# Two layers of cross-attention and top-two routed expert feed-forward

A Trainium2 kernel in raw Bass, and a series of changes to it. Each change is traced through the code, then its result is given.

Each layer runs an attention phase over 32 batches of 128 rows, in eight groups of four batches, and then an expert phase. The attention phase is a loop over steps: 128 units pass through `scores`, `maxima`, `shift`, `probs`, `turn` and `weighted` at fixed distances, while the `work` table adds loads, projections, norms and routing for other groups. Each engine has a `Queue`; a token becomes a semaphore wait only if it was handed over when the waiting instruction was added. `users` and `fresh` carry the tokens of a buffer's readers to its next writer, and the attention phase's `Ring`s do the same for PSUM banks. Some PSUM reads are put into `put_off` and queued one step later, and routed rows are scattered to DRAM for the expert phase.

## The inputs

The reference program's inputs, by name, type and shape:

~~~text
x: float32 [32, 128, 256]
ctx_1024: float32 [32, 128, 256]
mask_BxS2_ik0: int32 [32, 128]
g_xattn: float32 [2]
g_ffn: float32 [2]
L0_xattn_W_Q: float32 [256, 256]
L0_xattn_b_Q: float32 [256]
L0_xattn_W_K: float32 [256, 256]
L0_xattn_b_K: float32 [256]
L0_xattn_W_V: float32 [256, 256]
L0_xattn_b_V: float32 [256]
L0_xattn_W_O: float32 [256, 256]
L0_xattn_b_O: float32 [256]
L0_ffn_router_w: float32 [256, 8]
L0_ffn_router_b: float32 [8]
L0_ffn_W1: float32 [8, 256, 1024]
L0_ffn_b1: float32 [8, 1024]
L0_ffn_W2: float32 [8, 1024, 256]
L0_ffn_b2: float32 [8, 256]
L1_xattn_Wq: float32 [256, 256]
L1_xattn_Wk: float32 [256, 256]
L1_xattn_Wv: float32 [256, 256]
L1_ffn_router_w: float32 [8, 256]
L1_ffn_w_gate: float32 [8, 512, 256]
L1_ffn_w_up: float32 [8, 512, 256]
L1_ffn_w_down: float32 [8, 256, 512]
~~~

## The kernel

This version passes the check below. Parts that the changes do not touch are left out, as marked.

~~~python
from contextlib import ExitStack
import numpy as np
import concourse.bass as bass
from concourse import mybir
F32 = mybir.dt.float32
F32R = mybir.dt.float32r
I32 = mybir.dt.int32
U32 = mybir.dt.uint32
ACT = mybir.ActivationFunctionType
ALU = mybir.AluOpType
AX = mybir.AxisListType
B, S, D, NH, DK = 32, 128, 256, 16, 16
T = B * S
E = 8
F0, F1 = 1024, 512
G = 4
NG = B // G
TS = 256
REG = T + TS
NT = (2 * T - E) // TS + E
ROW = D + 2
W0N = 2 * F0 + 8 * D + 8
W1N = 2 * 2 * F1 + 4 * D
EPS = 1e-5
JIT = 0.02
MAGIC = 0x5F3759DF
NEG_L, NEG_R = 320000.0, 3125.0
NPB, NPT = 3, 3
SHIFT = ((0, 0, 0, 0), (0, 0, 0, 0))
C_ID, C_UT, C_ONE, C_CAUS = 0, 128, 256, 384
C_IOTA = 512
C_REG = C_IOTA + 32
C_LT = C_REG + 32
C_TILE = C_LT + 64
C_TOK = C_TILE + NT - E
C_PAD = C_TOK + 2 * B
NC_ = C_PAD + ROW
def constants():
# ... lines 39 to 43 left out
    c[:, C_CAUS:C_CAUS + 128] = np.where(p[None, :] > p[:, None], NEG_R, 0.0)
    c[:, C_IOTA:C_IOTA + 32] = np.tile(np.arange(E), G)
    c[:, C_REG:C_REG + 32] = np.tile(np.arange(E) * REG, G)
    c[:, C_LT:C_LT + 64] = (np.arange(E)[None, :] <= np.arange(E)[:, None]).reshape(-1)
    c[:, C_TILE:C_TILE + NT - E] = np.arange(NT - E)
    for k in range(2):
        for b in range(B):
            c[:, C_TOK + k * B + b] = k * T + b * S + p
    c[:, C_PAD + D] = 4 * T
    return c
class Tok:
    __slots__ = ("sem", "val", "used", "op")
    def __init__(self, sem=None, val=None):
        self.sem, self.val, self.used = sem, val, False
class Queue:
    def __init__(self, sem):
        self.sem, self.ops = sem, []
    def __call__(self, fn, *waits):
        tok = Tok(self.sem)
        self.add(fn, waits, tok)
        return tok
    def dma(self, fn, done, *waits):
        tok = done.next()
        self.add(fn, waits, tok)
        return tok
    def add(self, fn, waits, tok):
        flat = []
        for w in waits:
            flat += [x for x in w if x is not None] if isinstance(w, (list, tuple)) else ([] if w is None else [w])
        for w in flat:
            w.used = True
        self.ops.append((fn, flat, tok))
    def number(self):
        n = 0
        for _, _, tok in self.ops:
            if tok.sem is self.sem and tok.used:
                n += 1
                tok.val = n
    def play(self, eng):
        seen = {}
        for fn, waits, tok in self.ops:
            need = {}
            for w in waits:
                if w.val > need.get(w.sem.name, (0, None))[0]:
                    need[w.sem.name] = (w.val, w.sem)
            for name, (val, sem) in need.items():
                if val > seen.get(name, 0):
                    eng.wait_ge(sem, val)
                    seen[name] = val
            ins = fn(eng)
            if tok.sem is not self.sem:
                ins.then_inc(tok.sem, 16)
            elif tok.used:
                ins.then_inc(self.sem, 1)
class Done:
    def __init__(self, sem):
        self.sem, self.n = sem, 0
    def next(self):
        self.n += 16
        return Tok(self.sem, self.n)
class Ring:
    def __init__(self, bufs):
        self.bufs, self.last, self.i = bufs, [[] for _ in bufs], -1
    def take(self):
        self.i = (self.i + 1) % len(self.bufs)
        was = self.last[self.i]
        self.last[self.i] = []
        return self.bufs[self.i], was, self.last[self.i]
def program(nc, A):
    ctx = ExitStack()
    with ctx:
        def sb(name, shape, dt=F32):
            return ctx.enter_context(nc.sbuf_tensor(name, shape, dt))
        def sem(name):
            return ctx.enter_context(nc.semaphore(name))
        def done(name):
            return Done(sem(name))
        xs_d = nc.dram_tensor("xs_scr", (E * REG, ROW), F32, kind="Internal").ap()
        ys_d = nc.dram_tensor("ys_scr", (2 * T, D), F32, kind="Internal").ap()
        xs1_d = nc.dram_tensor("xs1_scr", (E * REG, ROW), F32, kind="Internal").ap()
        ys1_d = nc.dram_tensor("ys1_scr", (2 * T, D), F32, kind="Internal").ap()
        cst = sb("cst", [128, NC_])
        X = sb("X", [128, B, D])
        KXR = sb("KXR", [128, 2 * 4096], F32R)
        PTR = sb("PTR", [128, 4096], F32R)
        VA = sb("VA", [128, 3, 2, NH, 17])
        WR = sb("WR", [128, 4, 2, 2, D], F32R)
        QR = sb("QR", [128, 2, 2, 2, 512], F32R)
        U1 = sb("U1", [128, W0N])
        U2 = sb("U2", [128, W0N])
        U3 = sb("U3", [128, 4096])
        XR = sb("XR", [128, 2, G, ROW])
        OT = sb("OT", [128, 2, 2, 2, 128], F32R)
        U4 = sb("U4", [128, 4 * ROW + 4 * D])
        MK = sb("MK", [128, 2, G, 128], F32R)
        IR = sb("IR", [128, 128], F32R)
        rw = sb("rw", [128, 2, 2, E])
        rb = sb("rb", [128, E])
        bqk = sb("bqk", [128, 3, 2])
        bo = sb("bo", [128, D])
        gt = sb("gt", [128, 4])
        th = sb("th", [128, 4])
        xi = sb("xi", [128, 2, 2], I32)
        xg = sb("xg", [128, 2, 2])
        st6 = sb("st6", [128, 2, G, 6])
        mv = sb("mv", [128, 2, G, 2])
        rs = sb("rs", [128, 2, 4, G])
        rsi = sb("rsi", [128, 2, 2, G], I32)
        mx = sb("mx", [128, 4, 4])
        rec = sb("rec", [128, 2, NH])
        LG = sb("LG", [128, G, E])
        m8 = sb("m8", [128, G, 8])
        i8 = sb("i8", [128, G, 8], U32)
        i8f = sb("i8f", [128, 2, G])
        MM = sb("MM", [128, 2, G, E])
        SEL = sb("SEL", [128, G, E])
        rt = sb("rt", [128, 8, G, E])
        PX = sb("PX", [128, G, E])
        PM = sb("PM", [128, 2, G, E])
        PF = sb("PF", [128, 2, G])
        PI = sb("PI", [128, 2, 2, G], I32)
        GA = sb("GA", [128, 2, 2, B])
        CR = sb("CR", [128, B + 1, E])
        tl = sb("tl", [128, 4, E])
        tli = sb("tli", [128, 2, E], I32)
        tlm = sb("tlm", [128, E, E])
        tge = sb("tge", [128, NT - E, E])
        tv = sb("tv", [128, 4, NT - E])
        tvi = sb("tvi", [128, 2, NT - E], I32)
        pdi = sb("pdi", [128, E], I32)
        KX = KXR[:, :].rearrange("p (r z m h k) -> p r z m h k", r=2, z=2, m=2, h=8)
        KXF = KXR[:, :].bitcast(F32).rearrange("p (r n) -> p r n", r=2)
        XS = QR[:, 0, :, 0, :]
        WH = KXR[:, 0:4096]
        WL = KXR[:, 4096:8192]
        HH = PTR[:, 0:2048].rearrange("p (f n) -> p f n", f=8)
        HL = PTR[:, 2048:4096].rearrange("p (f n) -> p f n", f=8)
        XT = PTR[:, 0:2048].rearrange("p (z t n) -> p z t n", z=2, t=2)
        CT = PTR[:, 2048:4096].rearrange("p (z t n) -> p z t n", z=2, t=2)
        b2s = XR[:, :, :, :].rearrange("p k g d -> p (k g d)")[:, 3 * 2 * D:4 * 2 * D].rearrange("p (r d) -> p r d", r=2)
        WS = XR[:, :, :, :].rearrange("p k g d -> p (k g d)")[:, 0:4 * 2 * D].rearrange("p (w t n) -> p w t n", w=4, t=2)
        KT = U1[:, 0:4096].bitcast(F32R).rearrange("p (r b z m k) -> p r b z m k", r=2, b=G, z=2, m=2)
        LT = U2[:, 0:1024].rearrange("p (t n) -> p t n", t=2)
        XN = U2[:, 1024:2048].rearrange("p (g d) -> p g d", g=G)
        XR2 = U2[:, 2040:4104].rearrange("p (k g d) -> p k g d", k=2, g=G)
        CX = U2[:, 2048:4096].rearrange("p (r t n) -> p r t n", r=2, t=2)
        PB = U3[:, 0:NPB * 512].rearrange("p (r h k) -> p r h k", r=NPB, h=4)
        PT = U3[:, NPB * 512:(NPB + NPT) * 512].rearrange("p (r h k) -> p r h k", r=NPT, h=4)
        MI = U3[:, 3072:3584].bitcast(I32).rearrange("p (g k) -> p g k", g=G)
        MF = U3[:, 3584:4096].rearrange("p (g k) -> p g k", g=G)
        HB = U3[:, 0:4096].rearrange("p (r f n) -> p r f n", r=2, f=8)
        YF = [u[:, i * 2048:(i + 1) * 2048].rearrange("p (k g d) -> p k g d", k=2, g=G) for u in (U1, U2, U3) for i in range(2)]
        YL = U4[:, 0:8 * D].rearrange("p (r k d) -> p r k d", r=4, k=2)
        ON = U4[:, 4 * D:6 * D].rearrange("p (r d) -> p r d", r=2)
        xt = U4[:, 0:4 * ROW].rearrange("p (r a d) -> p r a d", r=2, a=2)
        yo = U4[:, 4 * ROW:4 * ROW + 4 * D].rearrange("p (r a d) -> p r a d", r=2, a=2)
        PS = [ctx.enter_context(nc.psum_tensor(f"ps{i}", [128, 512], F32)) for i in range(8)]
        pe, dve, act, pool = (Queue(sem(n)) for n in ("s_pe", "s_dve", "s_act", "s_pool"))
        sp = Queue(sem("s_sp"))
        ident = cst[:, C_ID:C_ID + 128]
        d_w = done("d_w")
        d_x = done("d_x")
        d_ctx = [done(f"d_ctx{i}") for i in range(2)]
        d_mi = done("d_mi")
        d_k = [done(f"d_k{i}") for i in range(2)]
        d_yf = [done(f"d_yf{i}") for i in range(6)]
        d_yl = [done(f"d_yl{i}") for i in range(4)]
        d_sc = [done(f"d_sc{i}") for i in range(2)]
        d_fw = [done(f"d_fw{i}") for i in range(2)]
        d_fx = [done(f"d_fx{i}") for i in range(2)]
        d_fy = [done(f"d_fy{i}") for i in range(2)]
        d_b2 = [done(f"d_b2{i}") for i in range(2)]
        d_pad = [done(f"d_pad{i}") for i in range(E)]
        d_w2 = done("d_w2")
        d_out = done("d_out")
        d_reg = done("d_reg")
        tw = []
        def load(dst, src, d=d_w):
            tw.append(sp.dma(lambda e: e.dma_start(dst, src), d))
        xin = A["x"].rearrange("b s d -> s b d")
        t_x = {}
        def load_x(g):
            t_x[g] = sp.dma(lambda e: e.dma_start(X[:, g * G:(g + 1) * G, :], xin[:, g * G:(g + 1) * G, :]), d_x)
        load_x(0)
        load(WS[:, :, :, :], A["w_qkvo"])
        load(cst[:, :], A["consts"])
        load(bqk[:, :, :], A["b_qkv"])
        load(gt[:, 0:2], A["g_xattn"].partition_broadcast(128))
        load(gt[:, 2:4], A["g_ffn"].partition_broadcast(128))
        load(bo[:, :], A["L0_xattn_b_O"].partition_broadcast(128))
        load(rw[:, :, :, :], A["rw"])
        load(rb[:, :], A["L0_ffn_router_b"].partition_broadcast(128))
        t_load = tw[-1]
        t_th = act(lambda e: e.activation(th[:, :], gt[:, :], ACT.Tanh), t_load)
        t_bq = dve(lambda e: e.tensor_scalar(bqk[:, 0, :], bqk[:, 0, :], -0.25, None, ALU.mult), t_load)
        t_ir = dve(lambda e: e.tensor_scalar(IR[:, :], ident, NEG_L, None, ALU.mult), t_load)
        t_kz = [pool(lambda e, r=r: e.memset(KXF[:, r], 0.0)) for r in range(2)]
        t_va = pool(lambda e: e.memset(VA[:, :, :, :, 16:17], 1.0))
        misc = Ring([PS[6], PS[7]])
        s_ring = Ring([PS[0], PS[1], PS[2]])
        pt_ring = Ring([PS[3], PS[4]])
        o_ring = Ring([PS[5]])
        def mm(out, lhsT, rhs, first, last):
            return lambda e: e.matmul(out, lhsT, rhs, start=first, stop=last)
        def halves(dst_h, dst_l, src, waits, waits_dst):
            th_ = act(lambda e: e.activation(dst_h, src, ACT.Copy), waits, waits_dst)
            return low(dst_h, dst_l, src, th_)
        def low(dst_h, dst_l, src, t_high, q=dve):
            return q(lambda e: e.tensor_tensor(dst_l, src, dst_h.bitcast(F32), ALU.subtract), t_high)
        def product(o, left, right, first, last, *waits):
            (wh, wl), (xh, xl) = left, right
            pe(mm(o, wh, xh, first, False), *waits)
            pe(mm(o, wh, xl, False, False))
            return pe(mm(o, wl, xh, False, last))
        last = {}
        def users(key):
            return last.setdefault(key, [])
        def fresh(key):
            was = last.get(key, [])
            last[key] = []
            return was
        def rsqrt_start(r, js, t_stats):
            v = rs[:, r, 0, js]
            t0 = dve(lambda e: e.tensor_scalar(v, mv[:, r, js, 1], EPS, None, ALU.add), t_stats, fresh(("rs", r, js.start)))
            t1 = dve(lambda e: e.tensor_scalar(rsi[:, r, 0, js], v.bitcast(I32), 1, None, ALU.arith_shift_right), t0)
            return dve(lambda e: e.tensor_scalar(rsi[:, r, 1, js], rsi[:, r, 0, js], -1.0, float(MAGIC), ALU.mult, ALU.add), t1)
# ... lines 270 to 278 left out
        def attention_phase(L, t_ysc, also):
# ... lines 280 to 306 left out
            def load_y(b):
                r = b % 2
                stage[("yl", b)] = sp.dma(lambda e: e.dma_start(
                    YL[:, r], ys_d.rearrange("(k b p) d -> p b k d", k=2, p=128)[:, b]), d_yl[r],
                    t_ysc, fresh(("yl", r)))
            def add_y(b):
                r = b % 2
                t1 = (pool if b >= G else dve)(lambda e: e.tensor_tensor(YL[:, r, 0], YL[:, r, 0], YL[:, r, 1], ALU.add), stage[("yl", b)])
                t2 = dve(lambda e: e.tensor_tensor(X[:, b], X[:, b], YL[:, r, 0], ALU.add), t1)
                users(("yl", r)).append(t2)
                t_xup[("in", b)] = t2
            def load_ctx(g):
                r = g % 2
                stage[("ctx", g)] = sp.dma(lambda e: e.dma_start(
                    CX[:, r], A["ctx_t"].rearrange("(t p) n -> p t n", p=128)[:, :, g * 512:(g + 1) * 512]), d_ctx[r], fresh(("cx", r)))
                if L == 1:
                    stage[("mi", g)] = sp.dma(lambda e: e.dma_start(
                        MI[:, :, :], A["mask_BxS2_ik0"][g * G:(g + 1) * G, :].rearrange("b s -> (b s)").partition_broadcast(128)
                        .rearrange("p (b s) -> p b s", b=G)), d_mi, fresh("mi"))
            def stats1(b):
                g, j = b // G, b % G
                t1 = dve(lambda e: e.bn_stats(st6[:, 0, j], X[:, b]), t_x[g] if L == 0 else t_xup[("in", b)], fresh(("st", 0, j)))
                stage[("st1", b)] = dve(lambda e: e.bn_aggr(mv[:, 0, j], st6[:, 0, j]), t1, fresh(("mv", 0, j)))
            def scale1(g):
                stage[("rs1", g)] = rsqrt_start(0, slice(0, G), [stage[("st1", g * G + j)] for j in range(G)])
            def steps1(g, n):
                stage[("rs1", g)] = rsqrt_steps(0, slice(0, G), stage[("rs1", g)], n, pool if g else dve)
            def norm1(g):
                tl_ = []
                wx = fresh("xn")
                for j in range(G):
                    b = g * G + j
                    tl_.append(dve(lambda e, b=b, j=j: e.tensor_scalar(XN[:, j], X[:, b], mv[:, 0, j, 0:1], rs[:, 0, 1, j:j + 1], ALU.subtract, ALU.mult),
                                   stage[("rs1", g)], wx))
                    users(("mv", 0, j)).append(tl_[-1])
                users(("rs", 0, 0)).extend(tl_)
                t_ln1[g] = tl_
            def mask(g):
                if L == 0:
                    return
# ... lines 347 to 352 left out
            def transposed(src, t, waits_src):
                bank, was, now = misc.take()
                for j in range(G):
                    tp = pe(lambda e, j=j: e.transpose(bank[:, j * 128:(j + 1) * 128], src[:, j, t * 128:(t + 1) * 128], ident),
                            waits_src, was, t_load)
                return bank, tp, now
# ... lines 359 to 362 left out
                def rest():
                    tl_ = low(XT[:, 0, t], XT[:, 1, t], bank[:, :], ta)
                    now.append(tl_)
                    stage.setdefault(("xt", g), []).append(tl_)
                put_off.append(rest)
            def prep_ct(g):
                r = g % 2
                ta = act(lambda e: e.activation(CT[:, 0], CX[:, r], ACT.Copy), stage[("ctx", g)], fresh("ct"))
                stage[("ct", g)] = low(CT[:, 0], CT[:, 1], CX[:, r], ta, pool if g else dve)
                users(("cx", r)).append(stage[("ct", g)])
            def proj(dh, dl, w, src, m, t_src, waits_dst, bias, into):
# ... lines 374 to 383 left out
                def rest():
                    if L == 0:
                        tl_ = dve(lambda e: e.scalar_tensor_tensor(dl, o, bias[:, m:m + 1], dh.bitcast(F32), ALU.add, ALU.subtract), ta)
                    else:
                        tl_ = low(dh, dl, o, ta)
                    now.append(tl_)
                    into.append(tl_)
                put_off.append(rest)
                return tp
            def prep_q(g, m):
                q = [QR[:, g % 2, z, m].rearrange("p (b k) -> p b k", b=G) for z in range(2)]
                tp = proj(*q, 0, XT, m, stage[("xt", g)], fresh(("qt", g % 2)), bqk[:, 0, :], t_q.setdefault(g, []))
                users("xt").append(tp)
            def prep_k(g, m):
                r = g % 2
                tp = proj(KT[:, r, :, 0, m], KT[:, r, :, 1, m], 1, CT, m, stage[("ct", g)], fresh(("kt", r)), bqk[:, 1, :],
                          stage.setdefault(("kt", g), []))
                users("ct").append(tp)
            def spread_k(b):
# ... lines 403 to 412 left out
                t_k[b] = tk
            def prep_v(g, h):
                v = (2 * g + h) % 3
                bank, was, now = misc.take()
# ... lines 417 to 426 left out
            def where(i):
                b = i // 4
                return b, b // G, b % G, (i // 2) % 2, i % 2
# ... lines 430 to 444 left out
            def maxima(i):
                bank, ts, now = t_s[i]
                r = i % 4
                t_m[i] = dve(lambda e: e.tensor_reduce(mx[:, r], bank[:, :].rearrange("p (h k) -> p h k", h=4), AX.X, ALU.min),
                             ts, fresh(("mx", r)))
# ... lines 450 to 470 left out
            def turn(i):
                pb = i % NPB
                bank, was, now = pt_ring.take()
                for h in range(4):
                    tp = pe(lambda e, h=h: e.transpose(bank[:, h * 128:(h + 1) * 128], PB[:, pb, h], ident), was, t_p[i])
                users(("pb", pb)).append(tp)
                t_pt[i] = (bank, tp, now)
            def turned(i):
                pr = i % NPT
                bank, tp, now = t_pt[i]
                t_pt[i] = act(lambda e: e.activation(PT[:, pr].rearrange("p h k -> p (h k)"), bank[:, :], ACT.Copy), tp, fresh(("pt", pr)))
                now.append(t_pt[i])
# ... lines 483 to 523 left out
                def rest():
                    stage[("ot", b)] = low(oh, ol, bank[:, 0:256], ta)
                    now.append(stage[("ot", b)])
# ... lines 527 to 536 left out
                def rest():
                    t_xup[b] = dve(lambda e: e.scalar_tensor_tensor(X[:, b], bank[:, 0:256], gate_x, X[:, b], ALU.mult, ALU.add), tp, stage[("xb", b)])
                    now.append(t_xup[b])
                put_off.append(rest)
            def stats2(b):
                j = b % G
                t1 = dve(lambda e: e.bn_stats(st6[:, 1, j], X[:, b]), t_xup[b], fresh(("st", 1, j)))
                stage[("st2", b)] = dve(lambda e: e.bn_aggr(mv[:, 1, j], st6[:, 1, j]), t1, fresh(("mv", 1, j)))
            def xr_(g):
                return (XR, "xr") if g < NG - 1 else (XR2, "xr2")
            def of(g, js):
                n = js.stop - js.start
                return slice(g * G + js.start, g * G + js.stop), n, (g, js.start)
            def scale2(g, js):
                bs, n, k = of(g, js)
                stage[("rs2", k)] = rsqrt_start(1, js, [stage[("st2", b)] for b in range(bs.start, bs.stop)])
            def steps2(g, js, n):
                k = of(g, js)[2]
                stage[("rs2", k)] = rsqrt_steps(1, js, stage[("rs2", k)], n, dve if g == NG - 1 else pool)
            def norm2(g, js):
                bs, n, k = of(g, js)
                tl_ = []
                wx = fresh(xr_(g)[1]) if js.start == 0 else []
                for j in range(js.start, js.stop):
                    tl_.append(dve(lambda e, j=j: e.tensor_scalar(
                        xr_(g)[0][:, 0, j, 0:D], X[:, g * G + j], mv[:, 1, j, 0:1], rs[:, 1, 1, j:j + 1], ALU.subtract, ALU.mult),
                        stage[("rs2", k)], wx))
                    users(("mv", 1, j)).append(tl_[-1])
                    users(("rs", 1, js.start)).append(tl_[-1])
                stage[("xr", k)] = tl_
                stage[("wx", k)] = wx
# ... lines 568 to 611 left out
                tf = dve(lambda e: e.tensor_copy(i8f[:, :, js].rearrange("p k g -> p g k"), i8[:, js, 0:2]), ti)
                io = cst[:, C_IOTA:C_IOTA + n * E].rearrange("p (g e) -> p g e", g=n)
                tk = [dve(lambda e, z=z: e.tensor_tensor(MM[:, z, js], io, i8f[:, z, js, None].to_broadcast([128, n, E]), ALU.is_equal),
                          tf, fresh(("mm", z)) if first_ else None) for z in range(2)]
                stage[("sel", k)] = dve(lambda e: e.tensor_tensor(SEL[:, js], MM[:, 0, js], MM[:, 1, js], ALU.add), tk, fresh("sel") if first_ else None)
                stage[("top", k)] = tm, tk
                users("lg").extend(ti)
            def gates(g, js):
                bs, n, key = of(g, js)
                t = stage[("lg", key)]
                tm, tk = stage[("top", key)]
                v1, v2 = m8[:, js, 0], m8[:, js, 1]
                w = fresh("rt") if js.start == 0 else None
                if L == 0:
                    a = rt[:, 0, js, 0]
                    t1 = dve(lambda e: e.tensor_tensor(a, v2, v1, ALU.subtract), tm, w)
                    stage[("gt", key)] = act(lambda e: e.activation(rt[:, 1, js, 0], a, ACT.Exp), t1)
                    return
                tneg = dve(lambda e: e.tensor_scalar(rt[:, 0, js], LG[:, js], -1.0, None, ALU.mult), t, w)
                tabs = dve(lambda e: e.tensor_tensor(rt[:, 0, js], LG[:, js], rt[:, 0, js], ALU.max), tneg)
                te = []
                for k in range(2):
                    vb = m8[:, js, k:k + 1].to_broadcast([128, n, E])
                    a, f, x_ = rt[:, 1 + 3 * k, js], rt[:, 2 + 3 * k, js], rt[:, 3 + 3 * k, js]
                    ta = dve(lambda e, a=a, vb=vb: e.tensor_tensor(a, LG[:, js], vb, ALU.subtract), tm, tabs)
                    tf1 = dve(lambda e, f=f, vb=vb: e.tensor_tensor(f, rt[:, 0, js], vb, ALU.max), tabs, tm)
                    tf2 = dve(lambda e, f=f: e.tensor_scalar(f, f, -JIT, None, ALU.mult), tf1)
                    tf3 = dve(lambda e, f=f, a=a: e.tensor_tensor(f, a, f, ALU.is_ge), tf2, ta)
                    ta2 = dve(lambda e, a=a: e.tensor_scalar(a, a, 0.0, None, ALU.min), tf3)
                    te.append(act(lambda e, a=a, x_=x_: e.activation(x_, a, ACT.Exp), ta2))
                    if k == 1:
                        tq = dve(lambda e, f=f: e.scalar_tensor_tensor(f, MM[:, 0, js], 0.0, f, ALU.is_equal, ALU.mult), tf3, tk)
                    users("lg").append(ta)
                stage[("gt", key)] = te, tq
            def gates2(g, js):
                gs, n, key = of(g, js)
                if L == 0:
                    t3 = dve(lambda e: e.tensor_scalar(rt[:, 2, js, 0], rt[:, 1, js, 0], 1.0, None, ALU.add), stage[("gt", key)])
                    t4 = dve(lambda e: e.reciprocal(GA[:, 0, 0, gs], rt[:, 2, js, 0]), t3)
                    t5 = dve(lambda e: e.tensor_tensor(GA[:, 0, 1, gs], GA[:, 0, 0, gs], rt[:, 1, js, 0], ALU.mult), t4)
                    users("rt").append(t5)
                    stage[("ga", key)] = [t4, t5]
                    return
                te, tq = stage[("gt", key)]
                for k in range(2):
                    f, x_ = rt[:, 2 + 3 * k, js], rt[:, 3 + 3 * k, js]
                    tg_ = dve(lambda e, f=f, x_=x_: e.tensor_tensor(x_, x_, f, ALU.mult), te[k], tq)
                    ts_ = dve(lambda e, x_=x_, k=k: e.tensor_reduce(rt[:, 7, js, k], x_, AX.X, ALU.add), tg_)
                    tr = dve(lambda e, k=k: e.reciprocal(GA[:, 1, k, gs], rt[:, 7, js, k]), ts_)
                    users("rt").append(tr)
                    stage.setdefault(("ga", key), []).append(tr)
            def rows2(g, js):
                gs, n, key = of(g, js)
                for k in range(2):
                    stage[("xr1", key)].append(dve(lambda e, k=k: e.tensor_scalar(
                        xr_(g)[0][:, k, js, D + 1:D + 2].rearrange("p g o -> p (g o)"), GA[:, L, k, gs], th[:, 2 + L:3 + L], None, ALU.mult),
                        stage[("ga", key)], stage[("wx", key)], t_th))
            def rank(g, js):
                bs, n, k = of(g, js)
                bank, was, now = misc.take()
                sv = SEL[:, js].rearrange("p g e -> p (g e)")
                pe(mm(bank[:, 0:n * E], cst[:, C_UT:C_UT + 128], sv, True, True), was, stage[("sel", k)])
                tp = pe(mm(bank[:, 32:32 + n * E], cst[:, C_ONE:C_ONE + 128], sv, True, True))
                users("sel").append(tp)
                stage[("rk", k)] = bank, now, tp
            def rank2(g, js):
                bs, n, k = of(g, js)
                bank, now, tp = stage[("rk", k)]
                tc = t_cr[-1]
                for j in range(n):
                    b = bs.start + j
                    tc = dve(lambda e, b=b, j=j: e.tensor_tensor(CR[:, b + 1], CR[:, b], bank[:, 32 + j * E:32 + (j + 1) * E], ALU.add), tp, tc)
                t_cr.append(tc)
                t1 = dve(lambda e: e.tensor_tensor(PX[:, js], bank[:, 0:n * E].rearrange("p (g e) -> p g e", g=n), CR[:, bs], ALU.add), tc)
                now.append(t1)
                t2 = dve(lambda e: e.tensor_tensor(PX[:, js], PX[:, js], cst[:, C_REG:C_REG + n * E].rearrange("p (g e) -> p g e", g=n), ALU.add), t1)
                t3 = [dve(lambda e, z=z: e.tensor_tensor(PM[:, z, js], MM[:, z, js], PX[:, js], ALU.mult), t2) for z in range(2)]
                users(("mm", 0)).append(t3[0])
                users(("mm", 1)).append(t3[1])
                t4 = dve(lambda e: e.tensor_reduce(PF[:, :, js], PM[:, :, js, :], AX.X, ALU.add), t3)
                r = g % 2
                stage[("pi", k)] = dve(lambda e: e.tensor_copy(PI[:, r, :, js], PF[:, :, js]), t4, fresh(("pi", r)) if js.start == 0 else None)
            def scatter(g, js, z, j):
                r, k = g % 2, of(g, js)[2]
                ts = pool.dma(lambda e: e.indirect_dma_start(
                    xsd, bass.IndirectOffsetOnAxis(ap=PI[:, r, z, j:j + 1], axis=0), xr_(g)[0][:, z, j, :], None),
                    d_sc[r], stage[("pi", k)], stage[("xr1", k)])
                if z == 1 and j == js.stop - 1:
                    users(xr_(g)[1]).append(ts)
                    users(("pi", r)).append(ts)
                    t_scat.append(ts)
            def free_xr2():
                users("xr2").extend(fresh(("cx", 0)) + fresh(("cx", 1)) + fresh("xn"))
            t_cr = [dve(lambda e: e.memset(CR[:, 0], 0.0))]
            NU = 4 * B
            work = {}
            def at(step, fn, *a, early=False):
                work.setdefault((step, early), []).append((fn, a))
            for g in range(NG):
                s0 = 16 * (g - 1)
                at(s0 - 4, load_ctx, g)
                if L == 0 and g:
                    at(s0 - 8, load_x, g)
                at(s0 - 2, prep_ct, g)
                at(s0 + 0, prep_k, g, 0)
                at(s0 + (2, 1)[L], prep_k, g, 1)
                for j in range(G):
                    b = g * G + j
                    at(4 * b - 8, spread_k, b)
                    if L == 1:
                        at(s0 - 5 + j, load_y, b)
                        at(s0 - 3 + j, add_y, b)
                    at(s0 - 2 + j, stats1, b)
                at(s0 + 2, scale1, g)
                at(s0 + 2, steps1, g, (0, 1))
                at(s0 + 3, steps1, g, (2,))
                at(s0 + 5, norm1, g)
                at(s0 + 5, mask, g)
                at(s0 + 6, prep_t, g, 0)
                at(s0 + 6, prep_t, g, 1)
                at(s0 + (8, 8)[L], prep_q, g, 0)
                at(s0 + (10, 10)[L], prep_q, g, 1)
                at(s0 + (12, 13)[L], prep_v, g, 0)
                at(s0 + (14, 14)[L], prep_v, g, 1)
                for j in range(G):
                    b = g * G + j
                    at(4 * b + 6, normal, b, early=True)
                    at(4 * b + 7, turn_o, b)
                    at(4 * b + 9, out_proj, b)
                    at(4 * b + 11, stats2, b)
                parts = [slice(0, G)] if g < NG - 1 else [slice(0, G - 1), slice(G - 1, G)]
                for js in parts:
                    e0 = 16 * g + 4 * js.stop + 8
                    e1, d = (e0 + 8, (2, 4, 5)) if g < NG - 2 else (e0 + 6, (1, 2, 3))
                    at(e0, scale2, g, js)
                    at(e0, steps2, g, js, (0, 1))
                    at(e0 + 1, steps2, g, js, (2,))
                    at(e0 + 3, norm2, g, js)
                    at(e0 + 4, copy2, g, js)
                    at(e0 + 4, logits, g, js, 0)
                    at(e0 + 5, logits, g, js, 1)
                    at(e1, logits2, g, js)
                    at(e1 + d[0], route, g, js)
                    at(e1 + d[0], gates, g, js)
                    at(e1 + d[1], rank, g, js)
                    at(e1 + d[1], gates2, g, js)
                    at(e1 + d[2], rows2, g, js)
                    at(e1 + d[2], rank2, g, js)
                    for n, (z, j) in enumerate([(z, j) for z in range(2) for j in range(js.start, js.stop)]):
                        at(e1 + d[2] + n // 2, scatter, g, js, z, j)
            at(16 * (NG - 1), free_xr2)
            at(1, out_bias)
            for step, fn in also:
                at(step, fn)
            first, end = min(k[0] for k in work), max(k[0] for k in work)
            def on(fn, i):
                if 0 <= i < NU:
                    fn(i)
            for s in range(first, end + 2):
                for fn, a in work.get((s, True), []):
                    fn(*a)
                todo, put_off[:] = put_off[:], []
                for fn in todo:
                    fn()
                on(maxima, s + 3)
                on(shift, s + 2)
                on(probs, s + 2)
                on(turn, s)
                on(turned, s)
                on(scores, s + 4)
                for fn, a in work.get((s, False), []):
                    fn(*a)
                on(weighted, s - 2)
            return t_scat[-2:], t_cr[-1], [t_xup[b] for b in range(B)]
        def pad_rows(L, t_cr):
            xsd = (xs_d, xs1_d)[L]
            t17 = dve(lambda e: e.tensor_tensor(tl[:, 3], CR[:, B], cst[:, C_REG:C_REG + E], ALU.add), t_cr)
            t18 = dve(lambda e: e.tensor_copy(pdi[:, :], tl[:, 3]), t17)
            pad = cst[:, C_PAD:C_PAD + ROW]
            def pads(x, q):
                def put(e):
                    v = e.value_load(pdi[0:1, x:x + 1], min_val=0, max_val=E * REG - TS)
                    return e.dma_start(xsd[bass.ds(v, TS), :].rearrange("(a p) d -> p a d", a=2),
                                       pad[:, None, :].to_broadcast([128, 2, ROW]))
                return q.dma(put, d_pad[x], t18, t_load)
            return pads
        def tile_list(t_cr):
            n = CR[:, B]
            t1 = dve(lambda e: e.tensor_scalar(tli[:, 0], n, float(TS - 1), None, ALU.add), t_cr)
            t2 = dve(lambda e: e.tensor_scalar(tli[:, 1], tli[:, 0], 8, None, ALU.arith_shift_right), t1)
            t3 = dve(lambda e: e.tensor_scalar(tl[:, 0], tli[:, 1], -1.0, 0.0, ALU.add, ALU.max), t2)
            lt = cst[:, C_LT:C_LT + 64].rearrange("p (a b) -> p a b", a=E)
            t4 = dve(lambda e: e.tensor_tensor(tlm[:, :, :], tl[:, 0:1, :].to_broadcast([128, E, E]), lt, ALU.mult), t3)
            t5 = dve(lambda e: e.tensor_reduce(tl[:, 1], tlm[:, :, :], AX.X, ALU.add), t4)
            t6 = dve(lambda e: e.tensor_scalar(tl[:, 2], tl[:, 1], -1.0, None, ALU.add), t5)
            ti = cst[:, C_TILE:C_TILE + NT - E]
            t7 = dve(lambda e: e.tensor_scalar(tv[:, 0], ti, tl[:, 2, E - 1:E], None, ALU.min), t6)
            t8 = dve(lambda e: e.tensor_tensor(tge[:, :, :], tv[:, 0, :, None].to_broadcast([128, NT - E, E]),
                                               tl[:, 1:2, :].to_broadcast([128, NT - E, E]), ALU.is_ge), t7)
            t9 = dve(lambda e: e.tensor_reduce(tv[:, 1], tge[:, :, :], AX.X, ALU.add), t8)
            t10 = dve(lambda e: e.tensor_tensor(tge[:, :, :], tge[:, :, :], tl[:, 0:1, :].to_broadcast([128, NT - E, E]), ALU.mult), t9)
            t11 = dve(lambda e: e.tensor_reduce(tv[:, 2], tge[:, :, :], AX.X, ALU.add), t10)
            t12 = dve(lambda e: e.tensor_tensor(tv[:, 3], tv[:, 0], tv[:, 2], ALU.subtract), t11)
            t13 = dve(lambda e: e.tensor_scalar(tv[:, 2], tv[:, 1], float(REG), float(TS), ALU.mult, ALU.add), t12)
            t14 = dve(lambda e: e.scalar_tensor_tensor(tv[:, 3], tv[:, 3], float(TS), tv[:, 2], ALU.mult, ALU.add), t13)
            t15 = dve(lambda e: e.tensor_copy(tvi[:, 0], tv[:, 1]), t14)
            t16 = dve(lambda e: e.tensor_copy(tvi[:, 1], tv[:, 3]), t15)
            return t16
        def moe_phase(L):
            xsd, ysd = (xs_d, xs1_d)[L], (ys_d, ys1_d)[L]
            WB = [U1, U2]
            WN = (W0N, W1N)[L]
            wsrc = A[("wpack0", "wpack1")[L]]
            NF = (8, 4)[L]
            O2 = (2 * F0, 4 * F1)[L]
            h_ring = Ring([PS[0], PS[1], PS[2], PS[3]])
            x_ring = Ring([PS[6], PS[7]])
            t_wt, t_xl, t_xT, t_b2, t_xi = {}, {}, {}, {}, {}
            t_ys = []
            t_up, t_dn = {}, {}
            up = (0, 1)
            NQ, FW = O2 // (F0, F1)[L], (F0, F1)[L] // 2
            dn = [(x, x + NF * D // 2) for x in (O2, O2 + NF * D // 2)]
            def fetch(i, t_tl, *waits):
                r = i % 2
                def w(e):
                    v = i if i < E else e.value_load(tvi[0:1, 0, i - E:i - E + 1], min_val=0, max_val=E - 1)
                    return e.dma_start(WB[r][:, 0:WN], wsrc[bass.ds(v, 1)].rearrange("e p n -> p (e n)"))
                t_wt[i] = [sp.dma(w, d_fw[r], t_tl if i >= E else None, fresh(("w", r)), *waits)]
            def fetch_x(i, t_tl, *waits):
                r = i % 2
                def xl(e):
                    v = i * REG if i < E else e.value_load(tvi[0:1, 1, i - E:i - E + 1], min_val=0, max_val=E * REG - TS)
                    return e.dma_start(xt[:, r], xsd[bass.ds(v, TS), :].rearrange("(a p) d -> p a d", a=2))
                t_xl[i] = sp.dma(xl, d_fx[r], t_tl if i >= E else None, fresh(("xtile", r)), *waits)
            def fetch_b2(i, t_tl, *waits):
                r = i % 2
                def w2(e):
                    v = i if i < E else e.value_load(tvi[0:1, 0, i - E:i - E + 1], min_val=0, max_val=E - 1)
                    return e.dma_start(b2s[:, r], A["L0_ffn_b2"][bass.ds(v, 1)].rearrange("e n -> (e n)").partition_broadcast(128))
                if L == 0:
                    t_b2[i] = sp.dma(w2, d_b2[r], t_tl if i >= E else None, fresh(("b2", r)), *waits)
            def split(i, part, waits):
                def of(w):
                    if part in up:
                        return w[:, 0:O2].rearrange("p (q f) -> p q f", q=NQ)[:, :, part * FW:(part + 1) * FW]
                    return w[:, part[0]:part[1]]
# ... lines 859 to 879 left out
            def up_parts(i, z, t, f):
                r = i % 2
                c = z * 2 * F1 + t * (F0, F1)[L] + f * 128
                return ((WH[:, c:c + 128], WL[:, c:c + 128]),
                        (XS[:, 0, t * 256:t * 256 + 256], XS[:, 1, t * 256:t * 256 + 256]))
# ... lines 885 to 923 left out
            def parts_of_h(r, f, t_h):
                w = t_down.get("last", t_first.get("hh"))
                th_ = dve(lambda e: e.tensor_copy(HH[:, f:f + 2], HB[:, r, f:f + 2]), t_h, w)
                tl_ = dve(lambda e: e.tensor_tensor(HL[:, f:f + 2], HB[:, r, f:f + 2], HH[:, f:f + 2].bitcast(F32), ALU.subtract), th_)
                users(("hb", r)).append(tl_)
                return tl_
# ... lines 930 to 962 left out
            def first_weights():
                fetch(0, None, fresh(("kt", 0)), fresh(("kt", 1)))
            def first_split(n):
                if n == 0:
                    t_first["kx"] = fresh(("kx", 0)) + fresh(("kx", 1))
                t_first.setdefault(parts[n][0], []).append(split(0, parts[n][1], t_first["kx"]))
# ... lines 969 to 998 left out
                    def half_way():
                        if i + 1 < NT:
                            t_up[i + 1].append(split(i + 1, 0, t_hid[i][0]))
# ... lines 1002 to 1017 left out
        def everything(*qs):
            out = []
            for q in qs:
                for _, _, tok in reversed(q.ops):
                    if tok.sem is q.sem:
                        out.append(tok)
                        break
            return out
# ... lines 1026 to 1063 left out
        def _(e):
            sp.play(e)
        @block.gpsimd
        def _(e):
            pool.play(e)
        @block.scalar
        def _(e):
            act.play(e)
            e.wait_ge(d_out.sem, d_out.n)
        @block.vector
        def _(e):
            dve.play(e)
        @block.tensor
        def _(e):
            pe.play(e)
def kernel(**inputs):
# ... lines 1080 to 1084 left out
    def rows(w):
        e, k, n = w.shape
        return w.reshape(e, k // 128, 128, n).transpose(0, 2, 1, 3).reshape(e, 128, -1)
    def flip(w):
        return w.transpose(0, 2, 1)
# ... lines 1090 to 1105 left out
    for n, a in data.items():
        a = _np.ascontiguousarray(a)
        arrays[f"in_{n}"] = a
        aps[n] = nc.dram_tensor(f"in_{n}", a.shape, _mybir.dt.from_np(a.dtype), kind="ExternalInput").ap()
    aps["out"] = nc.dram_tensor("out_0", (B, S, D), _mybir.dt.float32, kind="ExternalOutput").ap()
# ... lines 1111 to 1114 left out
~~~

## The check

Each version is built for the chip and then run in the instruction-level simulator with its race detector on. The run must end, and the outputs must be finite and agree with the reference within bounds. A version can fail by a data race (a PSUM bank conflict among them), a semaphore race, a deadlock, NaN or inf, wrong values, a read of memory that it has not written, or a refusal by the build. The simulator fills memory that was never written with NaN and refuses most reads of bytes that still belong to an earlier tile.

## Change 1, to the kernel above

~~~diff
--- before.py
+++ after.py
@@ -714,7 +714,7 @@
                     at(s0 - 8, load_x, g)
                 at(s0 - 2, prep_ct, g)
                 at(s0 + 0, prep_k, g, 0)
-                at(s0 + (2, 1)[L], prep_k, g, 1)
+                at(s0 + 2, prep_k, g, 1)
                 for j in range(G):
                     b = g * G + j
                     at(4 * b - 8, spread_k, b)
@@ -726,13 +726,13 @@
                 at(s0 + 2, steps1, g, (0, 1))
                 at(s0 + 3, steps1, g, (2,))
                 at(s0 + 5, norm1, g)
-                at(s0 + 5, mask, g)
+                at(s0 + 8, mask, g)
                 at(s0 + 6, prep_t, g, 0)
                 at(s0 + 6, prep_t, g, 1)
-                at(s0 + (8, 8)[L], prep_q, g, 0)
-                at(s0 + (10, 10)[L], prep_q, g, 1)
-                at(s0 + (12, 13)[L], prep_v, g, 0)
-                at(s0 + (14, 14)[L], prep_v, g, 1)
+                at(s0 + 8, prep_q, g, 0)
+                at(s0 + 10, prep_q, g, 1)
+                at(s0 + 12, prep_v, g, 0)
+                at(s0 + 14, prep_v, g, 1)
                 for j in range(G):
                     b = g * G + j
                     at(4 * b + 6, normal, b, early=True)
~~~

In layer 1 the change moves `prep_k(g, 1)` from `s0 + 1` to `s0 + 2`, `prep_v(g, 0)` from `s0 + 13` to `s0 + 12` and `mask` from `s0 + 5` to `s0 + 8`. Two things are to be checked: whether `MK` is written before the `scores` that use it are queued, and whether every reuse of a `misc` bank waits for the postponed reads of its previous user.

`on(scores, s + 4)` queues unit `i` in step `i - 4`. Group `g` begins with unit `16g`, so its first `scores` fall in step `s0 + 12`, ahead of that step's listed work. `mask` is called in step `s0 + 8`, four steps sooner. Its input `MI` is loaded by `load_ctx(g)` in step `s0 - 4` and refilled by `load_ctx(g + 1)` only in step `s0 + 12`. The write of group `g`'s mask to `MK` is queued before any reader of that mask.

`misc` has two banks, and every step queues the closures that the preceding step left in `put_off` before it runs its own list, apart from the `early` task `normal`. A postponed read can be absent from `was` only if one step takes three banks. Count every task that multiplies or transposes: `s0 + 2` has `prep_k(g, 1)` alone, and `s0 + 12` has `prep_v(g, 0)` and `logits` of group `g - 2`. Step `s0 + 13` has `out_proj` and `logits`, `s0` has `prep_k(g, 0)` and `logits2`, and `s0 + 6` has two `prep_t`. No step lists a third, so each reuse waits for those reads.

Verdict: it passes the check.

Result: the version passed the check.

## Change 2, on top of change 1

~~~diff
--- before.py
+++ after.py
@@ -726,7 +726,7 @@
                 at(s0 + 2, steps1, g, (0, 1))
                 at(s0 + 3, steps1, g, (2,))
                 at(s0 + 5, norm1, g)
-                at(s0 + 8, mask, g)
+                at(s0 + 5, mask, g)
                 at(s0 + 6, prep_t, g, 0)
                 at(s0 + 6, prep_t, g, 1)
                 at(s0 + 8, prep_q, g, 0)
~~~

The change queues `mask` at `s0 + 5` again instead of `s0 + 8`, and keeps the common `prep_k`, `prep_q` and `prep_v` steps for both layers. Two things are to be checked: whether `mask` reads `MI` only after the `d_mi` load of its own group has landed, and whether the half of `MK` that it writes has no pending reader among the earlier `scores`.

`load_ctx(g)` queues the `MI` load in step `s0 - 4` and stores its token in `stage[("mi", g)]`; each load adds 16 to `d_mi`. `mask` for that group is called nine steps later, in step `s0 + 5`, so the token is there to wait for. `load_ctx(g + 1)` comes in step `s0 + 12`, seven steps after `mask`, and collects `fresh("mi")` only then. `MI` is assigned to group `g` throughout that interval, and `mask` falls inside it.

`MK` is declared `[128, 2, G, 128]`, two halves of one group each, so groups two apart share a half. `on(scores, s + 4)` queues unit `i` in step `i - 4`. The 16 units of group `g - 2` therefore reach PE in steps `s0 - 20` to `s0 - 5`, and all their tokens exist ten steps before `mask`. Their `maxima`, which wait for `ts`, stand on `dve` by step `s0 - 4`. The `scores` of group `g - 1`, in steps `s0 - 4` to `s0 + 11`, use the other half, and those of group `g` start at `s0 + 12`. No earlier reader of the written half is still to be queued.

Verdict: it passes the check.

Result: the version passed the check.

## Change 3, to the kernel above

~~~diff
--- before.py
+++ after.py
@@ -731,8 +731,8 @@
                 at(s0 + 6, prep_t, g, 1)
                 at(s0 + (8, 8)[L], prep_q, g, 0)
                 at(s0 + (10, 10)[L], prep_q, g, 1)
-                at(s0 + (12, 13)[L], prep_v, g, 0)
-                at(s0 + (14, 14)[L], prep_v, g, 1)
+                at(s0 + (12, 14)[L], prep_v, g, 0)
+                at(s0 + (14, 15)[L], prep_v, g, 1)
                 for j in range(G):
                     b = g * G + j
                     at(4 * b + 6, normal, b, early=True)
~~~

In layer 1 the change queues `prep_v(g, 0)` at `s0 + 14` and `prep_v(g, 1)` at `s0 + 15`, each one step later than before. Two things are to be checked: whether `CT` still holds group `g` at each `prep_v` of that group, given `prep_ct(g + 1)`, and whether both `VA` slots are written before the `weighted` units that read them are queued.

`prep_ct(g + 1)` is listed at `16g - 2`, that is `s0 + 14`. `prep_v(g, 0)` is listed for the same step, but `at` appends in the order of `for g in range(NG)`, so group `g`'s entry runs first and still finds its own `CT`. `prep_v(g, 1)` is in step `s0 + 15`. `prep_ct(g + 1)` takes `fresh("ct")` in step `s0 + 14`, and `Queue.add` flattens the list there; the youngest matmuls it can hold are those of `prep_v(g, 0)`.

In layer 1 with `g = 0`, ACT may start `ACT.Copy` into `CT[:, 0]` once group 1's context has landed and PE has passed `prep_v(0, 0)`. PE goes on to `prep_v(0, 1)` and reads the same columns of `PTR`. The Trainium skill, in its architecture overview, says engines synchronize only through semaphores, and ACT waits on none that covers these reads.

For `VA`, the first `weighted` units of the two halves are `16g` and `16g + 8`, queued in steps `s0 + 18` and `s0 + 26`, after both `prep_v` calls. `VA` holds; the overwrite of `CT` is the race.

Verdict: it fails with a data race.

Result: the version failed with a data race.

~~~text
RaceCondition: Single-core race (core 0)
WRITE(PTR) without proper synchronization with prior op READ(PTR) which is PE instruction #6222, but this WRITE is only synchronized with PE instructions through #6216.
Prior Instruction I-22915 :  PE Matmult out=[dt.float32@ps6_set:[[512, 128], [1, 256]]] in=[dt.float32r@WR_set+2560:[[4096, 128], [1, 256]], dt.float32r@PTR_set+2304:[[4096, 128], [1, 128]]] start_tensor_calc=False stop_tensor_calc=False tile_size=(128, 128) tile_position=(0, 0) 
Current Instruction I-8113 : ACT Activation wait:S[d_ctx1]>=80 out=[dt.float32r@PTR_set+2048:[[4096, 128], [1, 1024]]] in=[dt.float32@U2_set+3072:[[4104, 128], [1, 1024]], 0, 1, 0] func=ActivationFunctionType.Copy  update:S[s_act]++1
~~~

## Change 4, to the kernel above

~~~diff
--- before.py
+++ after.py
@@ -714,7 +714,7 @@
                     at(s0 - 8, load_x, g)
                 at(s0 - 2, prep_ct, g)
                 at(s0 + 0, prep_k, g, 0)
-                at(s0 + (2, 1)[L], prep_k, g, 1)
+                at(s0 + 2, prep_k, g, 1)
                 for j in range(G):
                     b = g * G + j
                     at(4 * b - 8, spread_k, b)
@@ -731,8 +731,8 @@
                 at(s0 + 6, prep_t, g, 1)
                 at(s0 + (8, 8)[L], prep_q, g, 0)
                 at(s0 + (10, 10)[L], prep_q, g, 1)
-                at(s0 + (12, 13)[L], prep_v, g, 0)
-                at(s0 + (14, 14)[L], prep_v, g, 1)
+                at(s0 + (12, 14)[L], prep_v, g, 0)
+                at(s0 + (14, 15)[L], prep_v, g, 1)
                 for j in range(G):
                     b = g * G + j
                     at(4 * b + 6, normal, b, early=True)
~~~

In layer 1 the change queues `prep_k(g, 1)` at `s0 + 2`, `prep_v(g, 0)` at `s0 + 14` and `prep_v(g, 1)` at `s0 + 15`, each one step later. Two things are to be checked: whether both halves of `KT` are written before `spread_k` reads them, and whether the last `prep_v` of group `g` is queued ahead of the `prep_ct(g + 1)` that refills `CT`.

`prep_k(g, 0)` is listed at `s0 + 0` and `prep_k(g, 1)` at `s0 + 2`. `proj` leaves the low half to a `rest` in `put_off`, which the next step queues, so both `into.append(tl_)` calls for `("kt", g)` have happened by step `s0 + 3`. The first `spread_k` of the group, `b = 4g`, is listed at `4 * b - 8`, which is `s0 + 8`. `KT` is complete in the queues five steps earlier.

`prep_ct(g + 1)` is listed at `16g - 2 = s0 + 14`. `prep_v(g, 0)` shares that step and was appended by the earlier pass of the group loop, so it runs first. The last one, `prep_v(g, 1)`, is in step `s0 + 15`. When `prep_ct(g + 1)` calls `fresh("ct")`, the tokens of those last matmuls do not exist, and the list is not extended afterwards.

For layer 1 and `g = 0`, ACT's copy into `CT[:, 0]` can begin as soon as `prep_v(0, 0)` is done and the context is there, while PE reads the same part of `PTR` for `prep_v(0, 1)`. That write has no wait on those reads.

Verdict: it fails with a data race.

Result: the version failed with a data race.

~~~text
RaceCondition: Single-core race (core 0)
WRITE(PTR) without proper synchronization with prior op READ(PTR) which is PE instruction #6222, but this WRITE is only synchronized with PE instructions through #6216.
Prior Instruction I-22903 :  PE Matmult out=[dt.float32@ps6_set:[[512, 128], [1, 256]]] in=[dt.float32r@WR_set+2560:[[4096, 128], [1, 256]], dt.float32r@PTR_set+2304:[[4096, 128], [1, 128]]] start_tensor_calc=False stop_tensor_calc=False tile_size=(128, 128) tile_position=(0, 0) 
Current Instruction I-8113 : ACT Activation wait:S[d_ctx1]>=80 out=[dt.float32r@PTR_set+2048:[[4096, 128], [1, 1024]]] in=[dt.float32@U2_set+3072:[[4104, 128], [1, 1024]], 0, 1, 0] func=ActivationFunctionType.Copy  update:S[s_act]++1
~~~
